# Transformer layer: attention with split BF16 scores and a butterfly feed-forward block

A Trainium2 kernel in raw Bass, and a series of changes to it. Each change is traced through the code, then its result is given.

Each batch of `x` is layer-normalised on VectorE and GpSimd, transposed and projected on TensorE, and its queries and keys are split into three BF16 parts that pass through DRAM scratch tensors. Attention then runs as 8 turns of 32 steps: TensorE fills score banks `LEAD` steps ahead so that VectorE can take row maxima, which come back through `mrow` and a DMA as three extra rows of `qx`. ScalarE exponentiates the scores themselves, and TensorE weighs the values into PSUM bank 6. GpSimd combines the butterfly factors, and a pipelined loop over 8 blocks of 512 tokens does the output projection, residuals, normalisation and GELU feed-forward. Each engine has its own instruction stream, and counting semaphores order them; a finished DMA adds 16.

## The inputs

The reference program's inputs, by name, type and shape:

~~~text
L0_attn_x: float32 [4, 1024, 128]
L0_attn_W_qkv: float32 [128, 384]
L0_attn_b_qkv: float32 [384]
L0_attn_W_out: float32 [128, 128]
L0_attn_b_out: float32 [128]
L0_ffn_W_exp: float32 [128, 512]
L0_ffn_b_exp: float32 [512]
L0_ffn_up_weights: float32 [9, 256, 2, 2]
L0_ffn_up_bias: float32 [512]
L0_ffn_down_weights: float32 [9, 256, 2, 2]
L0_ffn_W_con: float32 [512, 128]
L0_ffn_b_con: float32 [128]
L0_ffn_down_bias: float32 [128]
~~~

## The kernel

This version passes the check below. Parts that the changes do not touch are left out, as marked.

~~~python
import math
from contextlib import ExitStack
import numpy as np
import concourse.bass as bass
from concourse import mybir
FP32 = mybir.dt.float32
BF16 = mybir.dt.bfloat16
ALU = mybir.AluOpType
ACT = mybir.ActivationFunctionType
AX = mybir.AxisListType
P = 128
B, N, E = 4, 1024, 128
H = 16
D = E // H
HG = 4
NG = H // HG
GROUPS = B * NG
KT = N // P
TILES = B * KT
QH = N // 2
QT = QH // P
UNITS = GROUPS * 2
PARTS = 3
PROD = PARTS * PARTS * D
ROWS = PROD + PARTS
VW = D + 1
HID = 512
HC = HID // P
STAGES = int(math.log2(HID))
EPS = 1e-5
ROT = (0, 1, 7)
MW = 96
LEAD = 11
STEPS = KT
TB = 512
BT = TB // P
BLOCKS = B * N // TB
def attention_ffn_kernel(nc, x, w_qkv, b_qkv, w_out, b_out, w_exp, b_exp, up_w, up_b, down_w,
                         w_con, b_con, down_b, out):
    q_dram = nc.dram_tensor("q_parts", (GROUPS, PARTS, D * HG, N), BF16, kind="Internal").ap()
    k_dram = nc.dram_tensor("k_parts", (GROUPS, PARTS, D * HG, N), BF16, kind="Internal").ap()
    v_dram = nc.dram_tensor("v_ones", (GROUPS, P, KT * HG * VW), FP32, kind="Internal").ap()
    o_dram = nc.dram_tensor("o_sums", (GROUPS, 2, HG * VW, QH), FP32, kind="Internal").ap()
    ctx = ExitStack()
    with ctx:
        def sb(name, shape, dt=FP32):
            return ctx.enter_context(nc.sbuf_tensor(name, shape, dt))
        def sem(name):
            return ctx.enter_context(nc.semaphore(name))
# ... lines 50 to 115 left out
        ps = ctx.enter_context(nc.psum_tensor("ps", [P, 8, 512], FP32))
# ... lines 117 to 180 left out
        rs_out = sem("rs_out")
        y2_normed = sem("y2_normed")
        res_ready = sem("res_ready")
        vones_ready = sem("vones_ready")
        lnc_ready = sem("lnc_ready")
        res_stored = [sem(f"res_stored{s}") for s in range(2)]
        block = ctx.enter_context(nc.Block())
        N_ATTN_W, N_FFN_W = 3, 6
        STORES = 2 * PARTS + 1
        KQ = 16 * (2 * PARTS + PARTS * PARTS)
        MROW = 16
        OST = 16 * HG
        CH = 5
        STEP_IT = 4 * STEPS
        TURNS = UNITS * STEPS // STEP_IT
        TURN_FILLS = 4 * (4 * STEPS + 1)
        assert TURN_FILLS % len(ROT) == 0
        BF_STEPS = 3 * 3 * STAGES + 2
        HBANK = (2, 3, 4, 6)
        def fill_of(c, k):
            return 4 * c + k + (max(c - 2, 0) // STEPS)
        def fill_of_m(u, last=False):
            return fill_of(u * STEPS + STEPS - 1, 3) + 1 + (0 if last else 8)
        @block.sync
        def _(sp):
            for b in range(B):
                sp.dma_start(x_all[:, b * KT:(b + 1) * KT, :],
                             x[b].rearrange("(t p) e -> p t e", p=P)).then_inc(x_loaded[b], 16)
# ... lines 209 to 212 left out
            sp.dma_start(wout[:, :], w_out).then_inc(w_out_loaded, 16)
            sp.dma_start(bout[:, :], b_out.partition_broadcast(P)).then_inc(w_out_loaded, 16)
            def load_group(slot, group):
                for j in range(PARTS):
                    r = j * PARTS * D
                    for half in range(2):
                        sp.dma_start(qx[r:r + PARTS * D, slot, half, :, :],
                                     q_dram[bass.ds(group, 1), :, :, half * QH:(half + 1) * QH]
                                     .rearrange("o i (e h) t -> (o i e) h t", h=HG)).then_inc(kq_loaded[slot], 16)
                    for i in range(PARTS):
                        sp.dma_start(kx[r + i * D:r + (i + 1) * D, slot].rearrange("r h t -> r (h t)"),
                                     k_dram[bass.ds(group, 1), j].rearrange("o (e h) t -> (o e) (h t)", h=HG)
                                     ).then_inc(kq_loaded[slot], 16)
            def load_v(slot, group):
                sp.dma_start(vg[:, slot].rearrange("p t h c -> p (t h c)"),
                             v_dram[bass.ds(group, 1)].rearrange("o p f -> (o p) f")).then_inc(v_loaded[slot], 16)
            def load_m_rows(turn, du, last=False):
                sp.wait_ge(max_read, turn * TURN_FILLS + fill_of_m(du, last) + 1)
                slot, half = (du // 2) % 2, du % 2
                sp.dma_start(qx[PROD:ROWS, slot, half, :, :].rearrange("i h t -> i (h t)"),
                             mrow[:, :]).then_inc(m_rows_loaded, 16)
            def store_o(turn, du):
                half = du % 2
                sp.wait_ge(o_bank_free, turn * 4 + du + 2)
                for h in range(HG):
                    sp.dma_start(o_dram[bass.ds(turn * 2 + du // 2, 1), half, h * VW:(h + 1) * VW, :]
                                 .rearrange("o c t -> (o c) t"),
                                 osb[32 * h:32 * h + VW, du, :]).then_inc(o_stored[half], 16)
            def load_o(bt, half):
                for j in range(2):
                    sp.dma_start(o_in[:, half, j, :],
                                 o_dram[bass.ds(bt * NG + 2 * j, 2), half, :, :]).then_inc(o_in_loaded[half], 16)
            def store_res(bt, half):
                sp.wait_ge(res_ready, bt * 2 + half + 1)
                sp.dma_start(out[bass.ds(bt, 1), half * TB:(half + 1) * TB, :]
                             .rearrange("o (t p) e -> p (o t) e", p=P),
                             x_all[:, bass.ds((bt * 2 + half) * BT, BT), :]
                             ).then_inc(res_stored[half], 16)
            def turn_dmas(turn, last):
                load_m_rows(turn, 1)
# ... lines 253 to 272 left out
                if not last:
                    sp.wait_ge(pv_done, turn * STEP_IT + STEP_IT)
                    load_v(1, turn * 2 + 3)
            def store_parts(b):
                s = b % 2
                for i, ready in enumerate((part1_ready, part2_ready, part3_ready)):
                    for w, dst in ((0, q_dram), (1, k_dram)):
                        sp.wait_ge(ready, 2 * b + w + 1)
                        sp.dma_start(dst[b * NG:(b + 1) * NG, i, :, :], qkp[:, s, i, w, :]
                                     ).then_inc(parts_stored[s], 16)
                    if i == 0:
                        sp.wait_ge(v_copied, b + 1)
                        sp.dma_start(v_dram[b * NG:(b + 1) * NG, :, :].rearrange("g p f -> p g f"),
                                     vst[:, s].rearrange("p g t h c -> p g (t h c)")).then_inc(parts_stored[s], 16)
            store_parts(0)
            store_parts(1)
            sp.wait_ge(ones_cleared, 1)
            sp.wait_ge(parts_stored[0], 16 * STORES)
            for slot in range(2):
                load_group(slot, slot)
                load_v(slot, slot)
            store_parts(2)
            store_parts(3)
            for s in range(2):
                sp.wait_ge(parts_stored[s], 16 * STORES * (B // 2))
            load_m_rows(0, 0)
            with sp.Fori(0, TURNS - 1) as turn:
                turn_dmas(turn, False)
            for half in range(2):
                sp.wait_ge(o_stored[half], OST * 3 * NG)
                load_o(0, half)
            turn_dmas(TURNS - 1, True)
            for t in (4, 5):
                sp.wait_ge(o_tr, t - 1)
                load_o(t // 2, t % 2)
            for half in range(2):
                sp.wait_ge(o_stored[half], OST * GROUPS)
            for t in (6, 7):
                sp.wait_ge(o_tr, t - 1)
# ... lines 312 to 316 left out
            for half in range(2):
                sp.wait_ge(res_stored[half], 16 * B)
        @block.gpsimd
        def _(pool):
            nc.gpsimd.memset(ident[:, :], 0.0).then_inc(consts_ready, 1)
            nc.gpsimd.memset(ident_bf[:, :], 0.0).then_inc(consts_ready, 1)
            nc.gpsimd.memset(one[:, :], 1.0).then_inc(consts_ready, 1)
            nc.gpsimd.memset(neghalf[:, :], -0.5).then_inc(consts_ready, 1)
            nc.gpsimd.memset(eps_c[:, :], EPS).then_inc(consts_ready, 1)
            nc.gpsimd.memset(mparts[:, PARTS * HG * QT:], 0.0).then_inc(consts_ready, 1)
            pool.wait_ge(consts_ready, 6)
            nc.gpsimd.memset(mv3[:, :, :, :].rearrange("p n t c -> p (n t c)"), 1.0).then_inc(lnc_ready, 1)
            nc.gpsimd.memset(zeros[:, :, :], 0.0).then_inc(lnc_ready, 1)
            for m in (ident, ident_bf):
                nc.gpsimd.affine_select(out=m[:, :], in_=m[:, :], compare_op=ALU.not_equal, fill=1.0,
                                        base=0, pattern=[[-1, P]], channel_multiplier=1).then_inc(consts_ready, 1)
            def batch_rstd(b):
                pool.wait_ge(mv_ready, b + 1)
                nc.gpsimd.tensor_tensor(veps[:, :], mv[:, b % 2, :, 1], eps_c[:, :], ALU.add).then_inc(veps_ready, 1)
                pool.wait_ge(veps_ready, b + 1)
                if b > 1:
                    pool.wait_ge(xn_ready, b - 1)
                nc.gpsimd.tensor_tensor(rstd[:, b % 2, :], veps[:, :], neghalf[:, :], ALU.pow).then_inc(rstd_ready, 1)
            batch_rstd(0)
            nc.gpsimd.memset(vst[:, :, :, :, :, :].rearrange("p s g t h c -> p (s g t h c)"),
                             math.sqrt(E)).then_inc(vones_ready, 1)
            pool.wait_ge(vones_ready, 1)
            batch_rstd(1)
            pool.wait_ge(rstd_ready, 2)
            nc.gpsimd.memset(kx[64:96, :, :, :].rearrange("p s h t -> p (s h t)"), 1.0).then_inc(ones_cleared, 1)
            pool.wait_ge(ones_cleared, 1)
            for b in range(B):
                if b + 2 < B:
                    batch_rstd(b + 2)
                for w in range(2):
                    pool.wait_ge(part2_ready, 2 * b + w + 1)
                    if b > 0 or w > 0:
                        pool.wait_ge(part3_ready, 2 * b + w)
                    nc.gpsimd.tensor_tensor(qkp[:, b % 2, 2, w, :], qkr[:, w, :], qkp[:, b % 2, 1, w, :],
                                            ALU.subtract).then_inc(part3_ready, 1)
            steps = [0]
            def then(ins):
                ins.then_inc(bf_step, 1)
                steps[0] += 1
                pool.wait_ge(bf_step, steps[0])
            def butterfly(y_in, y_out, w, stride, rows, transposed):
                nb = HID // (2 * stride)
                y = y_in.rearrange("p (n r j) -> p n r j", r=2, j=stride)
                wv = w.rearrange("p (n j c) -> p n c j", j=stride, c=4)
                shape = [rows, nb, 2, stride]
                for r in range(2):
                    c = slice(2 * r, 2 * r + 2) if transposed else slice(r, r + 3, 2)
                    then(nc.gpsimd.tensor_tensor(
                        bf_t[0:rows, r, :].rearrange("p (n o j) -> p n o j", o=2, j=stride),
                        y[:, :, r:r + 1, :].to_broadcast(shape), wv[:, :, c, :], ALU.mult))
                then(nc.gpsimd.tensor_tensor(y_out, bf_t[0:rows, 0, :], bf_t[0:rows, 1, :], ALU.add))
            def load_stage(n):
                w, stage = (up_w, n) if n < STAGES else (down_w, 2 * STAGES - 1 - n)
                pool.dma_start(wst[:, n % 2, :],
                               w[stage].rearrange("k o i -> (k o i)").partition_broadcast(P)
                               ).then_inc(bf_loaded[n % 2], 16)
            load_stage(0)
            load_stage(1)
            pool.wait_ge(w_ffn_loaded, 16 * N_FFN_W)
            pool.wait_ge(setup_copied, 2)
            for n in range(2 * STAGES):
                pool.wait_ge(bf_loaded[n % 2], 16 * (n // 2 + 1))
                w = wst[:, n % 2, :]
                k = n % STAGES
# ... lines 386 to 396 left out
            assert steps[0] == BF_STEPS
            pool.wait_ge(lnc_ready, 2)
            def scales(norms, n, ready, local, done, used, value):
                rows = len(range(*norms.indices(3)))
                pool.wait_ge(ready, n + 1)
                nc.gpsimd.tensor_tensor(ve3[:, norms, :], mv3[:, norms, :, 1],
                                        eps_c[:, 0:rows * BT].rearrange("p (r t) -> p r t", t=BT),
                                        ALU.add).then_inc(local, 1)
                nc.gpsimd.tensor_tensor(nm3[:, norms, :], zeros[:, 0:rows, :], mv3[:, norms, :, 0],
                                        ALU.subtract).then_inc(local, 1)
                pool.wait_ge(local, n * 3 + 2)
                if used is not None:
                    pool.wait_ge(used, value)
                nc.gpsimd.tensor_tensor(rs3[:, norms, :], ve3[:, norms, :],
                                        neghalf[:, 0:rows * BT].rearrange("p (r t) -> p r t", t=BT),
                                        ALU.pow).then_inc(local, 1)
                pool.wait_ge(local, n * 3 + 3)
                nc.gpsimd.tensor_tensor(nb3[:, norms, :], nm3[:, norms, :], rs3[:, norms, :],
                                        ALU.mult).then_inc(done, 1)
            def add_x(t, y, ready, done):
                pool.wait_ge(ready, t + 1)
                nc.gpsimd.tensor_tensor(x_all[:, bass.ds(t * BT, BT), :], x_all[:, bass.ds(t * BT, BT), :], y,
                                        ALU.add).then_inc(done, 1)
            def turn_pool(k, front, pair, back, first=False, last=False):
                if pair:
                    scales(slice(0, 2), k + 2, mv_pair, pool_pair, rs_pair, None if first else x1n_ready,
                           None if first else k + 1)
                if front:
                    add_x(k + 2, yb[:, :, :], y_normed, x1_ready)
                if back:
                    scales(slice(2, 3), k - 1, mv_out, pool_out, rs_out, None, 0)
                    if not last:
                        add_x(k - 1, y2[:, :, :], y2_normed, res_ready)
# ... lines 430 to 438 left out
        def _(act):
            act.dma_start(wexp[:, :], w_exp).then_inc(w_ffn_loaded, 16)
            act.dma_start(wcon[:, :, :], w_con.rearrange("(c p) e -> p c e", p=P)).then_inc(w_ffn_loaded, 16)
            act.dma_start(bexp[:, :], b_exp.rearrange("(o n) -> o n", o=1)).then_inc(w_ffn_loaded, 16)
            act.dma_start(upb[:, :], up_b.rearrange("(o n) -> o n", o=1)).then_inc(w_ffn_loaded, 16)
            act.dma_start(bcon[:, :], b_con.partition_broadcast(P)).then_inc(w_ffn_loaded, 16)
            act.dma_start(bdown[:, :], down_b.partition_broadcast(P)).then_inc(w_ffn_loaded, 16)
            act.wait_ge(consts_ready, 8)
            nc.scalar.copy(first_use[:, :], one[:, :])
            def copy_xt(b):
                for k in range(2):
                    act.wait_ge(xt_mm, 2 * b + k + 1)
                    nc.scalar.copy(xt[:, b % 2, k * 512:(k + 1) * 512], ps[:, k, :]).then_inc(xt_ready, 1)
            def add_bias(b, w):
                act.wait_ge(qk_mm, 2 * b + w + 1)
                if b > 0:
                    act.wait_ge(res1_ready, 2 * b + w - 1)
                nc.scalar.activation(qkf[:, w, :].rearrange("p (k n) -> p k n", k=2),
                                     ps[:, 2 + 2 * w:4 + 2 * w, :], ACT.Identity,
                                     bias=bqk[:, w:w + 1]).then_inc(qkf_ready, 1)
            def part1(b, w):
                act.wait_ge(qkf_ready, 2 * b + w + 1)
                if b > 1:
                    act.wait_ge(parts_stored[b % 2], 16 * STORES * (b // 2))
                nc.scalar.copy(qkp[:, b % 2, 0, w, :], qkf[:, w, :]).then_inc(part1_ready, 1)
            def part2(b, w):
                act.wait_ge(res1_ready, 2 * b + w + 1)
                nc.scalar.copy(qkp[:, b % 2, 1, w, :], qkr[:, w, :]).then_inc(part2_ready, 1)
            copy_xt(0)
            act.wait_ge(setup_copied, 1)
            for b in range(B):
                add_bias(b, 0)
                part1(b, 0)
                add_bias(b, 1)
                if b + 1 < B:
                    copy_xt(b + 1)
                part1(b, 1)
                part2(b, 0)
                part2(b, 1)
            act.wait_ge(setup_mm, 2)
            nc.scalar.copy(dn_y[:, 1, :], ps[:, 0, :]).then_inc(setup_copied, 1)
            def copy_o(turn, du):
                act.wait_ge(pv_done, turn * STEP_IT + STEPS * (du + 1))
                if du == 3:
                    act.wait_ge(o_stored[0], turn * (2 * OST) + 2 * OST)
                    act.wait_ge(o_stored[1], turn * (2 * OST) + OST)
                nc.scalar.copy(osb[:, du, :], ps[:, 6, :]).then_inc(o_bank_free, 1)
            def weights(turn):
                for s in range(STEP_IT):
                    if s % STEPS == 1 and s > 1:
                        copy_o(turn, s // STEPS - 1)
                    for j in range(2):
                        n = 2 * s + j
                        act.wait_ge(exp_scores, turn * 2 * STEP_IT + n + 1)
                        if j == 0 and s > 1:
                            act.wait_ge(pv_done, turn * STEP_IT + s - 1)
                        nc.scalar.activation(pr[:, n % 4, :, :], ps[:, 2 + 2 * j:4 + 2 * j, :],
                                             ACT.Exp).then_inc(exp_done, 1)
                copy_o(turn, 3)
            act.wait_ge(o_bank_free, 1)
            with act.Fori(0, TURNS - 1) as turn:
                weights(turn)
            weights(TURNS - 1)
            act.wait_ge(ffn_w_ready, 2)
            def copy_x1(t):
                act.wait_ge(x1_tr, t + 1)
                nc.scalar.copy(x1t[:, :], ps[:, 7, :]).then_inc(x1t_ready, 1)
            def gelu(t, c):
                act.wait_ge(h_mm, t * HC + c + 1)
                nc.scalar.activation(gt[:, c, :], ps[:, HBANK[c], :], ACT.Gelu,
                                     bias=bup[:, c:c + 1]).then_inc(gelu_done, 1)
            def copy_att(t):
                act.wait_ge(att_tr, t + 1)
                nc.scalar.copy(att_t[:, :], ps[:, 7, :]).then_inc(att_t_ready, 1)
            def norm0(k):
                act.wait_ge(rs_pair, k + 3)
                for tt in range(BT):
                    last = nc.scalar.activation(x1n[:, tt, :], x_all[:, bass.ds((k + 1) * BT + tt, 1), :]
                                                .rearrange("p o e -> p (o e)"), ACT.Identity,
                                                bias=nb3[:, 0, tt:tt + 1], scale=rs3[:, 0, tt:tt + 1])
                last.then_inc(x1n_ready, 1)
            def norm2(t):
                act.wait_ge(rs_out, t + 1)
                for tt in range(BT):
                    last = nc.scalar.activation(y2[:, tt, :], y2[:, tt, :], ACT.Identity,
                                                bias=nb3[:, 2, tt:tt + 1], scale=rs3[:, 2, tt:tt + 1])
                last.then_inc(y2_normed, 1)
            def turn_act(k, front, mid, ffn, back):
                if ffn:
                    for c in range(HC):
                        gelu(k, c)
                if front:
                    copy_att(k + 3)
                if mid:
                    norm0(k)
                    copy_x1(k + 1)
                if back:
                    norm2(k - 1)
            copy_x1(0)
            turn_act(0, True, True, True, False)
            with act.Fori(1, BLOCKS - 3) as k:
                turn_act(k, True, True, True, True)
            for k in range(BLOCKS - 3, BLOCKS):
                turn_act(k, False, k + 1 < BLOCKS, k < BLOCKS, True)
        @block.vector
        def _(dve):
            def batch_stats(b):
                dve.wait_ge(x_loaded[b], 16)
                for t in range(KT):
                    last = nc.vector.bn_stats(stats[:, t, :], x_all[:, b * KT + t, :])
                last.then_inc(stats_ready, 1)
                dve.wait_ge(stats_ready, b + 1)
                for t in range(KT):
                    last = nc.vector.bn_aggr(mv[:, b % 2, t, :], stats[:, t, :])
                last.then_inc(mv_ready, 1)
            def batch_xn(b):
                dve.wait_ge(rstd_ready, b + 1)
                dve.wait_ge(mv_ready, b + 1)
                if b > 0:
                    dve.wait_ge(xt_mm, 2 * b)
                for t in range(KT):
                    last = nc.vector.tensor_scalar(xn[:, t, :], x_all[:, b * KT + t, :], mv[:, b % 2, t, 0:1],
                                                   rstd[:, b % 2, t:t + 1], ALU.subtract, ALU.mult)
                last.then_inc(xn_ready, 1)
            batch_stats(0)
            dve.wait_ge(w_attn_loaded, 16 * N_ATTN_W)
            for w in range(2):
                nc.vector.tensor_copy(wqk[:, w, :].rearrange("p (g e h) -> p g e h", e=D, h=HG),
                                      wqkv[:, w * E:(w + 1) * E].rearrange("p (g h e) -> p g e h", e=D, h=HG)
                                      ).then_inc(perm_ready, 1)
                nc.vector.tensor_copy(brow_qk[:, w, :].rearrange("p (g e h) -> p g e h", e=D, h=HG),
                                      brow[:, w * E:(w + 1) * E].rearrange("p (g h e) -> p g e h", e=D, h=HG)
                                      ).then_inc(perm_ready, 1)
            batch_xn(0)
            dve.wait_ge(setup_mm, 1)
            nc.vector.tensor_copy(bqk[:, :], ps[:, 7, 0:2]).then_inc(setup_copied, 1)
            batch_stats(1)
            batch_xn(1)
            def residual(b, w):
                dve.wait_ge(part1_ready, 2 * b + w + 1)
                if b > 0:
                    dve.wait_ge(part2_ready, 2 * b + w - 1)
                    dve.wait_ge(part3_ready, 2 * b + w - 1)
                nc.vector.tensor_tensor(qkr[:, w, :], qkf[:, w, :], qkp[:, b % 2, 0, w, :],
                                        ALU.subtract).then_inc(res1_ready, 1)
            dve.wait_ge(vones_ready, 1)
            for b in range(B):
                s = b % 2
                residual(b, 0)
                if b + 2 < B:
                    batch_stats(b + 2)
                residual(b, 1)
                dve.wait_ge(v_mm, b + 1)
                if b > 1:
                    dve.wait_ge(parts_stored[s], 16 * STORES * (b // 2))
                for t in range(KT):
                    last = nc.vector.tensor_tensor(
                        vst[:, s, :, t, :, 0:D],
                        ps[:, 6 + t // 4, (t % 4) * P:(t % 4 + 1) * P].rearrange("p (g h e) -> p g h e", h=HG, e=D),
                        bv[:, :].rearrange("p (g h e) -> p g h e", h=HG, e=D), ALU.add)
                last.then_inc(v_copied, 1)
                if b + 2 < B:
                    batch_xn(b + 2)
            dve.wait_ge(v_copied, B)
            nc.vector.memset(ps[:, 6, :], 0.0).then_inc(o_bank_free, 1)
            def split_maxima(turn, du, step):
                if step == 0:
                    dve.wait_ge(max_read, turn * TURN_FILLS + fill_of(du * STEPS + STEPS - 1, 3) + 1)
                    ins = nc.vector.tensor_reduce(negm[:, :], mx[:, du % 2, :, :], AX.X, ALU.max, negate=True)
                else:
                    dve.wait_ge(mchain, turn * (4 * CH) + du * CH + step)
                if step == 1:
                    ins = nc.vector.tensor_copy(mparts[:, 0:HG * QT], negm[:, :])
                if step == 2:
                    ins = nc.vector.tensor_tensor(mres[:, :], negm[:, :], mparts[:, 0:HG * QT], ALU.subtract)
                if step == 3:
                    ins = nc.vector.tensor_copy(mparts[:, HG * QT:2 * HG * QT], mres[:, :])
                if step == 4:
                    ins = nc.vector.tensor_tensor(mparts[:, 2 * HG * QT:3 * HG * QT], mres[:, :],
                                                  mparts[:, HG * QT:2 * HG * QT], ALU.subtract)
                ins.then_inc(mchain, 1)
            def copy_m(turn, du, last=False):
                n = fill_of_m(du, last)
                dve.wait_ge(max_scores, turn * TURN_FILLS + n + 1)
                nc.vector.tensor_copy(mrow[:, :], ps[:, ROT[n % 3], :].bitcast(BF16)[0:PARTS * HG * QT, 0:P]
                                      ).then_inc(max_read, 1)
            def maxima(turn, c):
                r, u = c % STEPS, c // STEPS
                for k in range(4):
                    n = fill_of(c, k)
                    dve.wait_ge(max_scores, turn * TURN_FILLS + n + 1)
                    col = (r // 2) * QT + (r % 2) * 2 + k // 2
                    nc.vector.tensor_reduce(mx[:, u % 2, col, k % 2:k % 2 + 1], ps[:, ROT[n % 3], :], AX.X,
                                            ALU.max).then_inc(max_read, 1)
                    if c >= STEPS and 4 * r + k < CH:
                        split_maxima(turn, u - 1, 4 * r + k)
                if r == 1 and c > 1:
                    copy_m(turn, u - 1)
            for c in range(LEAD):
                maxima(0, c)
            with dve.Fori(0, TURNS - 1) as turn:
                for s in range(STEP_IT):
                    maxima(turn, s + LEAD)
            for s in range(STEP_IT - LEAD):
                maxima(TURNS - 1, s + LEAD)
            for step in range(CH):
                split_maxima(TURNS - 1, 3, step)
            copy_m(TURNS - 1, 3, True)
            dve.wait_ge(w_out_loaded, 32)
            dve.wait_ge(bf_step, BF_STEPS)
            dve.wait_ge(ffn_mm, 2)
            nc.vector.tensor_copy(wdn[:, :, :].rearrange("p c e -> p (c e)"), ps[:, 7, :]).then_inc(ffn_w_ready, 1)
            nc.vector.tensor_copy(bup[:, :], ps[:, 0, 0:HC]).then_inc(ffn_w_ready, 1)
            def divide(t):
                dve.wait_ge(o_tr, t + 1)
                o = ps[:, 0:2, 0:2 * H * VW].rearrange("p k (t c) -> p k t c", c=VW)
                r = rec[:, :].rearrange("p (k t) -> p k t", k=2)
                nc.vector.reciprocal(r, o[:, :, :, D]).then_inc(rec_ready, 1)
                dve.wait_ge(rec_ready, t + 1)
                nc.vector.tensor_tensor(att.rearrange("p (k t) (h d) -> p k (t h) d", k=2, d=D),
                                        o[:, :, :, 0:D], r.unsqueeze(3).to_broadcast([P, 2, 2 * H, D]),
                                        ALU.mult).then_inc(att_ready, 1)
            def read_y(t, first=False):
                if not first:
                    dve.wait_ge(x1_ready, t)
                dve.wait_ge(y_mm, t + 1)
                nc.vector.tensor_tensor(yb, ps[:, 0, :].rearrange("p (t e) -> p t e", e=E),
                                        bout[:, :].unsqueeze(1).to_broadcast([P, BT, E]), ALU.add
                                        ).then_inc(y_read, 1)
# ... lines 668 to 688 left out
            def norm1(k):
                dve.wait_ge(rs_pair, k + 3)
                for tt in range(BT):
                    last = nc.vector.tensor_scalar(yb[:, tt, :], yb[:, tt, :], mv3[:, 1, tt, 0:1],
                                                   rs3[:, 1, tt:tt + 1], ALU.subtract, ALU.mult)
                last.then_inc(y_normed, 1)
# ... lines 695 to 710 left out
            def copy_att(t):
                dve.wait_ge(att_tr, t + 1)
                nc.vector.tensor_copy(att_t, ps[:, 7, :]).then_inc(att_t_ready, 1)
# ... lines 714 to 727 left out
            def turn_dve(k, div, one, two, back):
                if two:
                    pair_stats(k, two, one, div)
                if back:
                    out_stats(k - 1, first=back == 1)
                if one:
                    norm1(k)
# ... lines 735 to 749 left out
        def _(pe):
# ... lines 751 to 755 left out
            def transpose_xn(b):
                pe.wait_ge(xn_ready, b + 1)
                for t in range(KT):
                    last = nc.tensor.transpose(ps[:, t // 4, (t % 4) * P:(t % 4 + 1) * P], xn[:, t, :], ident[:, :])
                    if t % 4 == 3:
                        last.then_inc(xt_mm, 1)
            transpose_xn(0)
            for b in range(B):
# ... lines 764 to 775 left out
                else:
                    pe.wait_ge(v_copied, b)
                for t in range(KT):
                    last = nc.tensor.matmul(ps[:, 6 + t // 4, (t % 4) * P:(t % 4 + 1) * P],
                                            xt[:, b % 2, t * P:(t + 1) * P], wqkv[:, 2 * E:3 * E],
                                            start=True, stop=True)
                last.then_inc(v_mm, 1)
            pe.wait_ge(w_ffn_loaded, 16 * N_FFN_W)
            for c in range(HC):
                last = nc.tensor.transpose(ps[:, 0, c * P:(c + 1) * P], wcon[:, c, :], ident[:, :])
            last.then_inc(setup_mm, 1)
            pe.wait_ge(setup_copied, 2)
            pe.wait_ge(qkf_ready, 2 * B)
            pe.wait_ge(v_copied, B)
            pe.wait_ge(o_bank_free, 1)
            def transpose_m(turn, du, last=False):
                n = fill_of_m(du, last)
                pe.wait_ge(mchain, turn * (4 * CH) + (du + 1) * CH)
                pe.wait_ge(max_read, turn * TURN_FILLS + n - 2)
                nc.tensor.transpose(ps[:, ROT[n % 3], :].bitcast(BF16)[0:MW, 0:P], mparts[:, :],
                                    ident_bf[:, :]).then_inc(max_scores, 1)
            def max_fill(turn, c, k):
                r, slot, j, half = c % STEPS, (c // (2 * STEPS)) % 2, k // 2, k % 2
                if c % (2 * STEPS) == 0 and k == 0:
                    pe.wait_ge(kq_loaded[slot], (turn + c // STEP_IT + 1) * KQ)
                h, qt, qhalf = r // 2, (r % 2) * 2 + j, (c // STEPS) % 2
                n = fill_of(c, k)
# ... lines 803 to 809 left out
            def score_pair(turn, s, j):
                slot, half, kt = s // (2 * STEPS), s // STEPS % 2, s % STEPS
                if kt == 0 and j == 0:
                    pe.wait_ge(m_rows_loaded, (turn * 4 + s // STEPS + 1) * MROW)
                if s > 0:
                    pe.wait_ge(exp_done, turn * (2 * STEP_IT) + 2 * s + j - 1)
                for h in range(2):
                    last = nc.tensor.matmul(ps[:, 2 + 2 * j + h, :], kx[0:ROWS, slot, 2 * j + h, kt * P:(kt + 1) * P],
                                            qx[0:ROWS, slot, half, 2 * j + h, :],
                                            start=True, stop=True)
                last.then_inc(exp_scores, 1)
            def weigh_v(turn, s):
                slot, kt = s // (2 * STEPS), s % STEPS
                pe.wait_ge(exp_done, turn * (2 * STEP_IT) + 2 * s + 2)
                if s % (2 * STEPS) == 0:
                    pe.wait_ge(v_loaded[slot], (turn + 1) * 16)
                if kt == 0:
                    pe.wait_ge(o_bank_free, turn * 4 + s // STEPS + 1)
                for h in range(HG):
                    last = nc.tensor.matmul(ps[32 * h:32 * h + VW, 6, :], vg[:, slot, kt, h, :],
                                            pr[:, 2 * (s % 2) + h // 2, h % 2, :],
                                            start=(kt == 0), stop=(kt == STEPS - 1))
                last.then_inc(pv_done, 1)
# ... lines 833 to 836 left out
                    def maxima(k):
                        if ahead:
                            max_fill(turn, s + LEAD, k)
# ... lines 840 to 858 left out
            def feedforward_weights():
                pe.wait_ge(w_out_loaded, 32)
                pe.wait_ge(bf_step, BF_STEPS)
                pe.wait_ge(max_read, TURN_FILLS * TURNS)
                for c in range(HC):
                    last = nc.tensor.transpose(ps[:, 7, c * P:(c + 1) * P], dn_y[:, 0, c * P:(c + 1) * P],
                                               ident[:, :])
                last.then_inc(ffn_mm, 1)
                for c in range(HC):
                    last = nc.tensor.matmul(ps[:, 0, c:c + 1], row_y[0:1, 1, c * P:(c + 1) * P], one[:, :],
                                            start=True, stop=True)
                last.then_inc(ffn_mm, 1)
            def untranspose(t, slot, use, first=False):
                pe.wait_ge(o_in_loaded[slot], (use + 1) * 32)
                if first:
                    pe.wait_ge(ffn_w_ready, 2)
                else:
                    pe.wait_ge(y_read, t)
                rows = 2 * HG * VW
                for tt in range(BT):
                    for j in range(2):
                        c = (tt % 2) * 2 * rows + j * rows
                        last = nc.tensor.transpose(ps[:, tt // 2, c:c + rows], o_in[:, slot, j, tt * P:(tt + 1) * P],
                                                   ident[0:rows, 0:rows])
                last.then_inc(o_tr, 1)
            def transpose_att(t):
                pe.wait_ge(att_ready, t + 1)
                for tt in range(BT):
                    last = nc.tensor.transpose(ps[:, 7, tt * P:(tt + 1) * P], att[:, tt, :], ident[:, :])
                last.then_inc(att_tr, 1)
            def project_out(t):
                pe.wait_ge(att_t_ready, t + 1)
                for tt in range(BT):
                    last = nc.tensor.matmul(ps[:, 0, tt * P:(tt + 1) * P], att_t[:, tt * P:(tt + 1) * P], wout[:, :],
                                            start=True, stop=True)
                last.then_inc(y_mm, 1)
            def beside_attention(n):
                if n == 0:
                    feedforward_weights()
                elif 1 <= n <= 9 and n % 3 == 1:
                    t = n // 3
                    untranspose(t, t % 2, t // 2, first=t == 0)
                elif 1 <= n <= 9 and n % 3 == 2:
                    transpose_att(n // 3)
                elif 1 <= n < 9:
                    project_out(n // 3 - 1)
# ... lines 905 to 909 left out
            turn_pe(TURNS - 1, True)
            project_out(2)
            pe.wait_ge(exp_done, 2 * STEP_IT * TURNS)
            pe.wait_ge(o_bank_free, UNITS + 1)
            def transpose_x1(t):
                pe.wait_ge(x1n_ready, t + 1)
                for tt in range(BT):
                    last = nc.tensor.transpose(ps[:, 7, tt * P:(tt + 1) * P], x1n[:, tt, :], ident[:, :])
                last.then_inc(x1_tr, 1)
            def hidden(t, c):
                if c == 0:
                    pe.wait_ge(x1t_ready, t + 1)
                nc.tensor.matmul(ps[:, HBANK[c], :], up_y[:, 0, c * P:(c + 1) * P], x1t[:, :],
                                 start=True, stop=True).then_inc(h_mm, 1)
            def contract(t, tt):
                for c in range(HC):
                    last = nc.tensor.matmul(ps[:, 5, tt * P:(tt + 1) * P], gt[:, c, tt * P:(tt + 1) * P],
                                            wdn[:, c, :], start=(c == 0), stop=(c == HC - 1))
                return last
            def turn_pe_ffn(k, front, slot, use, first=False, last=False):
                hidden(k, 0)
                hidden(k, 1)
                if front:
                    untranspose(k + 3, slot, use)
                hidden(k, 2)
                hidden(k, 3)
                if front:
                    transpose_att(k + 3)
                pe.wait_ge(gelu_done, k * HC + HC)
                if not first:
                    pe.wait_ge(y2_read, k)
                contract(k, 0)
                contract(k, 1)
                if front:
                    project_out(k + 3)
                contract(k, 2)
                if not last:
                    transpose_x1(k + 1)
                contract(k, 3).then_inc(y2_mm, 1)
            transpose_x1(0)
            turn_pe_ffn(0, True, 1, 1, first=True)
            with pe.Fori(0, (BLOCKS - 4) // 2) as i:
                turn_pe_ffn(i * 2 + 1, True, 0, i + 2)
                turn_pe_ffn(i * 2 + 2, True, 1, i + 2)
            for k in range(BLOCKS - 3, BLOCKS):
                turn_pe_ffn(k, False, 0, 0, last=k == BLOCKS - 1)
    return nc
NAMES = ["L0_attn_x", "L0_attn_W_qkv", "L0_attn_b_qkv", "L0_attn_W_out", "L0_attn_b_out", "L0_ffn_W_exp",
         "L0_ffn_b_exp", "L0_ffn_up_weights", "L0_ffn_up_bias", "L0_ffn_down_weights", "L0_ffn_W_con",
         "L0_ffn_b_con", "L0_ffn_down_bias"]
def kernel(**inputs):
# ... lines 961 to 964 left out
    for name in NAMES:
        a = np.ascontiguousarray(inputs[name])
        arrays[name] = a
        args.append(nc.dram_tensor(name, a.shape, mybir.dt.from_np(a.dtype), kind="ExternalInput").ap())
    out = nc.dram_tensor("out", (B, N, E), FP32, kind="ExternalOutput").ap()
# ... lines 970 to 973 left out
~~~

## The check

Each version is built for the chip and then run in the instruction-level simulator with its race detector on. The run must end, and the outputs must be finite and agree with the reference within bounds. A version can fail by a data race (a PSUM bank conflict among them), a semaphore race, a deadlock, NaN or inf, wrong values, a read of memory that it has not written, or a refusal by the build. The simulator fills memory that was never written with NaN and refuses most reads of bytes that still belong to an earlier tile.

## Change 1, to the kernel above

~~~diff
--- before.py
+++ after.py
@@ -188,7 +188,7 @@
         N_ATTN_W, N_FFN_W = 3, 6
         STORES = 2 * PARTS + 1
         KQ = 16 * (2 * PARTS + PARTS * PARTS)
-        MROW = 16
+        MROW = 16 * PARTS
         OST = 16 * HG
         CH = 5
         STEP_IT = 4 * STEPS
@@ -229,8 +229,9 @@
             def load_m_rows(turn, du, last=False):
                 sp.wait_ge(max_read, turn * TURN_FILLS + fill_of_m(du, last) + 1)
                 slot, half = (du // 2) % 2, du % 2
-                sp.dma_start(qx[PROD:ROWS, slot, half, :, :].rearrange("i h t -> i (h t)"),
-                             mrow[:, :]).then_inc(m_rows_loaded, 16)
+                for i in range(PARTS):
+                    sp.dma_start(qx[PROD + i:PROD + i + 1, slot, half, :, :].rearrange("o h t -> o (h t)"),
+                                 mrow[i * HG * QT:(i + 1) * HG * QT, :]).then_inc(m_rows_loaded, 16)
             def store_o(turn, du):
                 half = du % 2
                 sp.wait_ge(o_bank_free, turn * 4 + du + 2)
~~~

The change splits the single copy in `load_m_rows` into `PARTS` copies, one per row of `qx[PROD:ROWS]`, and sets `MROW` to `16 * PARTS`. Two things are to be checked: whether `copy_m` rewrites `mrow` only after all the copies of the previous unit have read it, and whether each `m_rows_loaded` count awaited in `score_pair` means that every row of that unit has landed.

`copy_m` writes the 48 partitions of `mrow`, and the three copies read rows 0-15, 16-31 and 32-47. PE waits for unit u's rows in `score_pair` at step 8u. Except for the last unit of all, the transpose of unit u + 1 has fill number 33u + 73, directly after `fill_of(8u + 17, 3)`. Step s issues c = s + 11, so that transpose comes no earlier than step 8u + 6, behind the wait on the same engine. With `last` the transpose comes directly after `fill_of(31, 3)`, no earlier than step 20, behind the wait for unit 2 at step 16. `copy_m` waits for `max_scores` of that transpose, so `mrow` is rewritten only after all three copies have ended.

One unit raises `m_rows_loaded` by 3 x 16 = 48, which is `MROW`. Unit U, counted over the turns, is awaited at 48(U + 1). SP issues the copies of U + 1 only after `max_read` counts the `copy_m` of U + 1, which follows PE's wait for U. No increment of a later unit can enter the count, so 48(U + 1) stands for every row of U. Each copy moves 16 x 128 = 2048 elements into the 4 x 512 of one row, in the same order.

Verdict: it passes the check.

Result: the version passed the check.

## Change 2, to the kernel above

This one passes the check and is taken as given; a later change starts from it.

~~~diff
--- before.py
+++ after.py
@@ -28,9 +28,10 @@
 HC = HID // P
 STAGES = int(math.log2(HID))
 EPS = 1e-5
+ONES_BF16 = float(np.array([0x3F803F80], np.uint32).view(np.float32)[0])
 ROT = (0, 1, 7)
 MW = 96
-LEAD = 11
+LEAD = 12
 STEPS = KT
 TB = 512
 BT = TB // P
@@ -187,7 +188,7 @@
         block = ctx.enter_context(nc.Block())
         N_ATTN_W, N_FFN_W = 3, 6
         STORES = 2 * PARTS + 1
-        KQ = 16 * (2 * PARTS + PARTS * PARTS)
+        KQ = 16 * 3 * PARTS
         MROW = 16
         OST = 16 * HG
         CH = 5
@@ -196,6 +197,7 @@
         TURN_FILLS = 4 * (4 * STEPS + 1)
         assert TURN_FILLS % len(ROT) == 0
         BF_STEPS = 3 * 3 * STAGES + 2
+        VECTOR_PART2 = 2
         HBANK = (2, 3, 4, 6)
         def fill_of(c, k):
             return 4 * c + k + (max(c - 2, 0) // STEPS)
@@ -219,10 +221,9 @@
                         sp.dma_start(qx[r:r + PARTS * D, slot, half, :, :],
                                      q_dram[bass.ds(group, 1), :, :, half * QH:(half + 1) * QH]
                                      .rearrange("o i (e h) t -> (o i e) h t", h=HG)).then_inc(kq_loaded[slot], 16)
-                    for i in range(PARTS):
-                        sp.dma_start(kx[r + i * D:r + (i + 1) * D, slot].rearrange("r h t -> r (h t)"),
-                                     k_dram[bass.ds(group, 1), j].rearrange("o (e h) t -> (o e) (h t)", h=HG)
-                                     ).then_inc(kq_loaded[slot], 16)
+                    sp.dma_start(kx[r:r + PARTS * D, slot].rearrange("r h t -> r (h t)"),
+                                 k_dram[bass.ds(group, 1), j].rearrange("o (e h) t -> o e (h t)", h=HG)
+                                 .to_broadcast([PARTS, D, HG * N])).then_inc(kq_loaded[slot], 16)
             def load_v(slot, group):
                 sp.dma_start(vg[:, slot].rearrange("p t h c -> p (t h c)"),
                              v_dram[bass.ds(group, 1)].rearrange("o p f -> (o p) f")).then_inc(v_loaded[slot], 16)
@@ -473,8 +474,9 @@
                 if b + 1 < B:
                     copy_xt(b + 1)
                 part1(b, 1)
-                part2(b, 0)
-                part2(b, 1)
+                if b < VECTOR_PART2:
+                    part2(b, 0)
+                    part2(b, 1)
             act.wait_ge(setup_mm, 2)
             nc.scalar.copy(dn_y[:, 1, :], ps[:, 0, :]).then_inc(setup_copied, 1)
             def copy_o(turn, du):
@@ -544,6 +546,8 @@
         def _(dve):
             def batch_stats(b):
                 dve.wait_ge(x_loaded[b], 16)
+                if b > 0:
+                    dve.wait_ge(mv_ready, b)
                 for t in range(KT):
                     last = nc.vector.bn_stats(stats[:, t, :], x_all[:, b * KT + t, :])
                 last.then_inc(stats_ready, 1)
@@ -574,6 +578,7 @@
             nc.vector.tensor_copy(bqk[:, :], ps[:, 7, 0:2]).then_inc(setup_copied, 1)
             batch_stats(1)
             batch_xn(1)
+            batch_stats(2)
             def residual(b, w):
                 dve.wait_ge(part1_ready, 2 * b + w + 1)
                 if b > 0:
@@ -581,13 +586,18 @@
                     dve.wait_ge(part3_ready, 2 * b + w - 1)
                 nc.vector.tensor_tensor(qkr[:, w, :], qkf[:, w, :], qkp[:, b % 2, 0, w, :],
                                         ALU.subtract).then_inc(res1_ready, 1)
+                if b >= VECTOR_PART2:
+                    dve.wait_ge(res1_ready, 2 * b + w + 1)
+                    nc.vector.tensor_copy(qkp[:, b % 2, 1, w, :], qkr[:, w, :]).then_inc(part2_ready, 1)
             dve.wait_ge(vones_ready, 1)
             for b in range(B):
                 s = b % 2
                 residual(b, 0)
+                if b == 0:
+                    batch_stats(3)
+                residual(b, 1)
                 if b + 2 < B:
-                    batch_stats(b + 2)
-                residual(b, 1)
+                    batch_xn(b + 2)
                 dve.wait_ge(v_mm, b + 1)
                 if b > 1:
                     dve.wait_ge(parts_stored[s], 16 * STORES * (b // 2))
@@ -597,10 +607,6 @@
                         ps[:, 6 + t // 4, (t % 4) * P:(t % 4 + 1) * P].rearrange("p (g h e) -> p g h e", h=HG, e=D),
                         bv[:, :].rearrange("p (g h e) -> p g h e", h=HG, e=D), ALU.add)
                 last.then_inc(v_copied, 1)
-                if b + 2 < B:
-                    batch_xn(b + 2)
-            dve.wait_ge(v_copied, B)
-            nc.vector.memset(ps[:, 6, :], 0.0).then_inc(o_bank_free, 1)
             def split_maxima(turn, du, step):
                 if step == 0:
                     dve.wait_ge(max_read, turn * TURN_FILLS + fill_of(du * STEPS + STEPS - 1, 3) + 1)
@@ -636,6 +642,8 @@
                     copy_m(turn, u - 1)
             for c in range(LEAD):
                 maxima(0, c)
+            dve.wait_ge(v_copied, B)
+            nc.vector.memset(ps[:, 6, :], 0.0).then_inc(o_bank_free, 1)
             with dve.Fori(0, TURNS - 1) as turn:
                 for s in range(STEP_IT):
                     maxima(turn, s + LEAD)
@@ -787,7 +795,6 @@
             pe.wait_ge(setup_copied, 2)
             pe.wait_ge(qkf_ready, 2 * B)
             pe.wait_ge(v_copied, B)
-            pe.wait_ge(o_bank_free, 1)
             def transpose_m(turn, du, last=False):
                 n = fill_of_m(du, last)
                 pe.wait_ge(mchain, turn * (4 * CH) + (du + 1) * CH)
~~~

## Change 3, on top of change 2

~~~diff
--- before.py
+++ after.py
@@ -286,12 +286,13 @@
                         sp.dma_start(v_dram[b * NG:(b + 1) * NG, :, :].rearrange("g p f -> p g f"),
                                      vst[:, s].rearrange("p g t h c -> p g (t h c)")).then_inc(parts_stored[s], 16)
             store_parts(0)
+            sp.wait_ge(ones_cleared, 2)
+            sp.wait_ge(parts_stored[0], 16 * STORES)
+            load_group(0, 0)
             store_parts(1)
-            sp.wait_ge(ones_cleared, 1)
-            sp.wait_ge(parts_stored[0], 16 * STORES)
-            for slot in range(2):
-                load_group(slot, slot)
-                load_v(slot, slot)
+            load_v(0, 0)
+            load_group(1, 1)
+            load_v(1, 1)
             store_parts(2)
             store_parts(3)
             for s in range(2):
@@ -344,11 +345,13 @@
             pool.wait_ge(vones_ready, 1)
             batch_rstd(1)
             pool.wait_ge(rstd_ready, 2)
-            nc.gpsimd.memset(kx[64:96, :, :, :].rearrange("p s h t -> p (s h t)"), 1.0).then_inc(ones_cleared, 1)
-            pool.wait_ge(ones_cleared, 1)
+            for slot in range(2):
+                nc.gpsimd.memset(kx[64:96, slot, :, :].rearrange("p h t -> p (h t)").bitcast(FP32), ONES_BF16
+                                 ).then_inc(ones_cleared, 1)
+                pool.wait_ge(ones_cleared, slot + 1)
+                batch_rstd(2 + slot)
+                pool.wait_ge(rstd_ready, 3 + slot)
             for b in range(B):
-                if b + 2 < B:
-                    batch_rstd(b + 2)
                 for w in range(2):
                     pool.wait_ge(part2_ready, 2 * b + w + 1)
                     if b > 0 or w > 0:
~~~

The change clears `kx[64:96]` slot by slot through an FP32 view, computes `batch_rstd(2)` and `batch_rstd(3)` before the pool loop, and issues `load_group(0, 0)` before `store_parts(1)`. Two things are to be checked: whether the `ONES_BF16` memsets leave BF16 ones everywhere before any load into `kx`, and whether the earlier `batch_rstd` and `parts_stored` waits can be met without a cycle among the engines.

`ONES_BF16` has the bits 0x3F803F80, two BF16 ones side by side. Each memset covers partitions 64-95 of one slot, `HG * N` = 4096 BF16 elements or exactly 2048 FP32 words, and adds one to `ones_cleared`. `sp.wait_ge(ones_cleared, 2)` stands before `load_group(0, 0)`, the first load into `kx`. Both slots hold ones before any copy lands, and rows 72-74 keep them.

Before its loop Pool now needs `mv_ready` at 3 and 4 and `xn_ready` at 1 and 2. In the version it starts from, VectorE runs `batch_xn(0)`, `batch_xn(1)` and `batch_stats(2)` before its loop, and `batch_stats(3)` right after `residual(0, 0)`, which waits only for `part1_ready` at 1. None of these waits for `part3_ready`, so Pool reaches its loop.

`sp.wait_ge(parts_stored[0], 16 * STORES)` asks for 112, the seven copies of `store_parts(0)`, all issued above it. The waits of ScalarE and VectorE on `parts_stored` begin at b = 2, so batch 0 depends on no later store. Groups 0 and 1 both belong to batch 0. There is no circle.

Verdict: it passes the check.

Result: the version passed the check.

## Change 4, to the kernel above

~~~diff
--- before.py
+++ after.py
@@ -574,6 +574,7 @@
             nc.vector.tensor_copy(bqk[:, :], ps[:, 7, 0:2]).then_inc(setup_copied, 1)
             batch_stats(1)
             batch_xn(1)
+            batch_stats(2)
             def residual(b, w):
                 dve.wait_ge(part1_ready, 2 * b + w + 1)
                 if b > 0:
@@ -585,9 +586,11 @@
             for b in range(B):
                 s = b % 2
                 residual(b, 0)
+                if b == 0:
+                    batch_stats(3)
+                residual(b, 1)
                 if b + 2 < B:
-                    batch_stats(b + 2)
-                residual(b, 1)
+                    batch_xn(b + 2)
                 dve.wait_ge(v_mm, b + 1)
                 if b > 1:
                     dve.wait_ge(parts_stored[s], 16 * STORES * (b // 2))
~~~

The change calls `batch_stats(2)` before the vector loop and `batch_stats(3)` in its first pass, and adds a `batch_xn(b + 2)` call before the `v_mm` wait. Two things are to be checked: whether `bn_stats` rewrites `stats` only after `bn_aggr` of the previous batch has read it, and whether each `xn_ready` count stands for exactly one batch written to `xn`.

`batch_stats(2)` waits for `stats_ready` at 3, and its eight `bn_aggr` then read `stats`; the last raises `mv_ready` to 3. VectorE goes on with `dve.wait_ge(vones_ready, 1)`, `residual(0, 0)` behind `part1_ready` at 1, and `batch_stats(3)` behind `x_loaded[3]`. Those three counts are raised by Pool, ScalarE and a DMA for other work, and `stats_ready` at 3 covers nothing after the last `bn_stats`. VectorE's first wait for `mv_ready` at 3 is in `batch_xn(2)`, after `residual(0, 1)`. So `bn_stats` of batch 3 rewrites `stats[:, 0, :]` with nothing ordering it after the `bn_aggr` of batch 2: a data race. VectorE's queue is strict FIFO, but the check asks for a wait here.

The pass also keeps its `batch_xn(b + 2)` after `v_copied`. Batch 2 is written to `xn` twice, raising `xn_ready` to 3 and 4, and 4 is what `transpose_xn(3)` waits for. That fault is a real one, but VectorE reaches `batch_stats(3)` before either call, so `stats` is met first.

Verdict: it fails with a data race.

Result: the version failed with a data race.

~~~text
RaceCondition: Single-core race (core 0)
WRITE(stats) without proper synchronization with prior op READ(stats) which is DVE instruction #62, but this WRITE is only synchronized with DVE instructions through #61.
Prior Instruction I-1721 : DVE BNStatsAggregate wait:S[stats_ready]>=3 out=[dt.float32@mv_set:[[32, 128], [1, 2]]] in=[dt.float32@stats_set:[[48, 128], [1, 6]]] 
Current Instruction I-1733 : DVE BNStats wait:S[x_loaded3]>=16 out=[dt.float32@stats_set:[[48, 128], [1, 6]]] in=[dt.float32@x_all_set+3072:[[4096, 128], [1, 128]]] 
~~~

## Change 5, on top of change 3

~~~diff
--- before.py
+++ after.py
@@ -197,8 +197,7 @@
         TURN_FILLS = 4 * (4 * STEPS + 1)
         assert TURN_FILLS % len(ROT) == 0
         BF_STEPS = 3 * 3 * STAGES + 2
-        VECTOR_PART2 = 2
-        HBANK = (2, 3, 4, 6)
+        PIECES = [(0, 0, TB, 2), (1, 0, TB, 3), (2, 0, TB, 4), (3, 0, TB // 2, 6), (3, TB // 2, TB // 2, 2)]
         def fill_of(c, k):
             return 4 * c + k + (max(c - 2, 0) // STEPS)
         def fill_of_m(u, last=False):
@@ -286,15 +285,15 @@
                         sp.dma_start(v_dram[b * NG:(b + 1) * NG, :, :].rearrange("g p f -> p g f"),
                                      vst[:, s].rearrange("p g t h c -> p g (t h c)")).then_inc(parts_stored[s], 16)
             store_parts(0)
+            store_parts(1)
             sp.wait_ge(ones_cleared, 2)
             sp.wait_ge(parts_stored[0], 16 * STORES)
             load_group(0, 0)
-            store_parts(1)
             load_v(0, 0)
+            store_parts(2)
+            store_parts(3)
             load_group(1, 1)
             load_v(1, 1)
-            store_parts(2)
-            store_parts(3)
             for s in range(2):
                 sp.wait_ge(parts_stored[s], 16 * STORES * (B // 2))
             load_m_rows(0, 0)
@@ -477,9 +476,8 @@
                 if b + 1 < B:
                     copy_xt(b + 1)
                 part1(b, 1)
-                if b < VECTOR_PART2:
-                    part2(b, 0)
-                    part2(b, 1)
+                part2(b, 0)
+                part2(b, 1)
             act.wait_ge(setup_mm, 2)
             nc.scalar.copy(dn_y[:, 1, :], ps[:, 0, :]).then_inc(setup_copied, 1)
             def copy_o(turn, du):
@@ -508,9 +506,10 @@
             def copy_x1(t):
                 act.wait_ge(x1_tr, t + 1)
                 nc.scalar.copy(x1t[:, :], ps[:, 7, :]).then_inc(x1t_ready, 1)
-            def gelu(t, c):
-                act.wait_ge(h_mm, t * HC + c + 1)
-                nc.scalar.activation(gt[:, c, :], ps[:, HBANK[c], :], ACT.Gelu,
+            def gelu(t, i):
+                c, start, n, bank = PIECES[i]
+                act.wait_ge(h_mm, t * len(PIECES) + i + 1)
+                nc.scalar.activation(gt[:, c, start:start + n], ps[:, bank, start:start + n], ACT.Gelu,
                                      bias=bup[:, c:c + 1]).then_inc(gelu_done, 1)
             def copy_att(t):
                 act.wait_ge(att_tr, t + 1)
@@ -530,8 +529,8 @@
                 last.then_inc(y2_normed, 1)
             def turn_act(k, front, mid, ffn, back):
                 if ffn:
-                    for c in range(HC):
-                        gelu(k, c)
+                    for i in range(len(PIECES)):
+                        gelu(k, i)
                 if front:
                     copy_att(k + 3)
                 if mid:
@@ -589,9 +588,6 @@
                     dve.wait_ge(part3_ready, 2 * b + w - 1)
                 nc.vector.tensor_tensor(qkr[:, w, :], qkf[:, w, :], qkp[:, b % 2, 0, w, :],
                                         ALU.subtract).then_inc(res1_ready, 1)
-                if b >= VECTOR_PART2:
-                    dve.wait_ge(res1_ready, 2 * b + w + 1)
-                    nc.vector.tensor_copy(qkp[:, b % 2, 1, w, :], qkr[:, w, :]).then_inc(part2_ready, 1)
             dve.wait_ge(vones_ready, 1)
             for b in range(B):
                 s = b % 2
@@ -926,10 +922,14 @@
                 for tt in range(BT):
                     last = nc.tensor.transpose(ps[:, 7, tt * P:(tt + 1) * P], x1n[:, tt, :], ident[:, :])
                 last.then_inc(x1_tr, 1)
-            def hidden(t, c):
-                if c == 0:
+            def hidden(t, i):
+                c, start, n, bank = PIECES[i]
+                if i == 0:
                     pe.wait_ge(x1t_ready, t + 1)
-                nc.tensor.matmul(ps[:, HBANK[c], :], up_y[:, 0, c * P:(c + 1) * P], x1t[:, :],
+                if i == 4:
+                    pe.wait_ge(gelu_done, t * len(PIECES) + 1)
+                nc.tensor.matmul(ps[:, bank, start:start + n], up_y[:, 0, c * P:(c + 1) * P],
+                                 x1t[:, start:start + n],
                                  start=True, stop=True).then_inc(h_mm, 1)
             def contract(t, tt):
                 for c in range(HC):
@@ -943,15 +943,17 @@
                     untranspose(k + 3, slot, use)
                 hidden(k, 2)
                 hidden(k, 3)
+                hidden(k, 4)
                 if front:
                     transpose_att(k + 3)
-                pe.wait_ge(gelu_done, k * HC + HC)
+                pe.wait_ge(gelu_done, k * len(PIECES) + len(PIECES) - 1)
                 if not first:
                     pe.wait_ge(y2_read, k)
                 contract(k, 0)
                 contract(k, 1)
                 if front:
                     project_out(k + 3)
+                pe.wait_ge(gelu_done, (k + 1) * len(PIECES))
                 contract(k, 2)
                 if not last:
                     transpose_x1(k + 1)
~~~

The change splits the fourth hidden chunk into two half-width `PIECES`, returns all `part2` copies to the scalar engine, and issues the slot-1 loads after `store_parts(3)`. Two things are to be checked: whether the new `gelu_done` wait in `hidden` frees bank 2 without a cycle between the engines, and whether the `gelu_done` counts before each `contract` cover every column of `gt` that it reads.

`hidden(k, 4)` writes columns 256-511 of bank 2 after waiting for `gelu_done` at 5k + 1, so ScalarE has read piece 0. `gelu(k, 0)` waits for `h_mm` at 5k + 1, raised by `hidden(k, 0)` earlier on PE. Before it ScalarE ends turn k - 1 with `copy_x1(k)`, which PE already awaited at `hidden(k, 0)`, and `norm2(k - 2)`, of a block whose `contract(k - 2, 3)` PE issued two turns before. PE already waited for all of block k's GELUs before `contract(k, 0)`; of its work ahead of that wait, only `transpose_att(k + 3)` now follows the new one, and it feeds `copy_att(k + 3)`, which ScalarE issues behind the GELUs, so there is no circle. `hidden(k + 1, 0)` reuses bank 2 after PE's wait for 5(k + 1), which includes piece 4's read.

`contract(k, tt)` reads 128 columns of all four chunks of `gt`. For tt = 0 and 1 these are columns 0-255, filled by pieces 0 to 3; PE has waited for 5k + 4, and ScalarE's FIFO queue raises the pieces in order. For tt = 2 and 3 chunk 3 comes from piece 4, and `pe.wait_ge(gelu_done, (k + 1) * len(PIECES))` stands before `contract(k, 2)`. Every column read is covered. The slot-1 loads may come late: no fill reads slot 1 before c = 16 in step 4, and `store_parts(3)` waits for no attention step.

Verdict: it passes the check.

Result: the version passed the check.

## Change 6, to the kernel above

~~~diff
--- before.py
+++ after.py
@@ -544,6 +544,8 @@
         def _(dve):
             def batch_stats(b):
                 dve.wait_ge(x_loaded[b], 16)
+                if b > 0:
+                    dve.wait_ge(mv_ready, b)
                 for t in range(KT):
                     last = nc.vector.bn_stats(stats[:, t, :], x_all[:, b * KT + t, :])
                 last.then_inc(stats_ready, 1)
@@ -574,6 +576,7 @@
             nc.vector.tensor_copy(bqk[:, :], ps[:, 7, 0:2]).then_inc(setup_copied, 1)
             batch_stats(1)
             batch_xn(1)
+            batch_stats(2)
             def residual(b, w):
                 dve.wait_ge(part1_ready, 2 * b + w + 1)
                 if b > 0:
~~~

The change makes `batch_stats` wait on `mv_ready` for every batch after the first and adds a `batch_stats(2)` call before the vector loop, whose own calls stay. Two things are to be checked: whether each `stats_ready` and `mv_ready` count still stands for the batch its waiter expects, and whether every write of `mv` is ordered against the reads of that slot in `batch_rstd`.

`batch_stats(1)` leaves `mv_ready` at 2. The added `batch_stats(2)` reads `stats` in eight `bn_aggr` and raises `mv_ready` to 3. The loop's first pass then calls `batch_stats(b + 2)`, which is batch 2 again. Its waits are `x_loaded[2]` at 16 and `mv_ready` at 2, both met before the first call's `bn_aggr` ran. Between the calls VectorE waits only for `vones_ready` and `part1_ready` at 1, raised by Pool and ScalarE for other work. So the second call's `bn_stats` rewrites `stats[:, 0, :]` with nothing ordering it after the first call's read: a data race.

The counts are shifted as well. The second call raises `stats_ready` to 4 but waits for 3, and raises `mv_ready` to 4, which lets `batch_rstd(3)` read `mv` before batch 3's figures exist.

For `mv`, `batch_rstd(2)` is let through by `mv_ready` at 3 and reads slot 0, while the second call's `bn_aggr` write the same slot; no line orders the two. These `bn_aggr` stand behind the `bn_stats` of the same call, so the fault on `stats` is met first.

Verdict: it fails with a data race.

Result: the version failed with a data race.

~~~text
RaceCondition: Single-core race (core 0)
WRITE(stats) without proper synchronization with prior op READ(stats) which is DVE instruction #62, but this WRITE is only synchronized with DVE instructions through #61.
Prior Instruction I-1723 : DVE BNStatsAggregate wait:S[stats_ready]>=3 out=[dt.float32@mv_set:[[32, 128], [1, 2]]] in=[dt.float32@stats_set:[[48, 128], [1, 6]]] 
Current Instruction I-1736 : DVE BNStats wait:S[mv_ready]>=2 out=[dt.float32@stats_set:[[48, 128], [1, 6]]] in=[dt.float32@x_all_set+2048:[[4096, 128], [1, 128]]] 
~~~
